# A change to a kernel

A Trainium2 kernel in Tile. Each change is traced through the code before it is run; then its result is given, and at the end why.

## The inputs

The reference program's inputs, by name, type and shape:

~~~text
L0_attn_x: float32 [1, 2048, 128]
L0_attn_w_down_q: float32 [64, 128]
L0_attn_w_down_kv: float32 [64, 128]
L0_attn_w_up_q: float32 [1024, 64]
L0_attn_w_up_k: float32 [1024, 64]
L0_attn_w_up_v: float32 [1024, 64]
L0_attn_w_out: float32 [128, 1024]
L0_attn_ln_scale: float32 [128]
L0_attn_ln_bias: float32 [128]
L0_ffn_Wg: float32 [16, 128]
L0_ffn_W1: float32 [16, 128, 128]
L0_ffn_b1: float32 [16, 128]
L0_ffn_W2: float32 [16, 128, 128]
L0_ffn_b2: float32 [16, 128]
L0_ffn_W3: float32 [16, 128, 128]
L0_ffn_b3: float32 [16, 128]
L1_attn_W_dkv: float32 [128, 32]
L1_attn_W_uk: float32 [32, 512]
L1_attn_W_uv: float32 [32, 512]
L1_attn_W_dq: float32 [128, 64]
L1_attn_W_uq: float32 [64, 512]
L1_attn_W_qr: float32 [64, 256]
L1_attn_W_kr: float32 [128, 32]
L1_attn_W_out: float32 [512, 128]
L1_attn_idx_wq: float32 [128, 256]
L1_attn_idx_wk: float32 [128, 64]
L1_attn_idx_w: float32 [4]
L1_attn_raw_delta: float32 [16]
L1_ffn_t_emb: float32 [4, 128]
L1_ffn_sw1: float32 [128, 256]
L1_ffn_sb1: float32 [256]
L1_ffn_sw3: float32 [128, 256]
L1_ffn_sb3: float32 [256]
L1_ffn_sw2: float32 [256, 128]
L1_ffn_sb2: float32 [128]
L1_ffn_w1: float32 [8, 128, 128]
L1_ffn_b1: float32 [8, 128]
L1_ffn_w2: float32 [8, 128, 128]
L1_ffn_b2: float32 [8, 128]
~~~

## The kernel

This version passes the check below. Parts that the changes do not touch are left out, as marked.

~~~python
from contextlib import ExitStack
import concourse.bass as bass
import concourse.tile as tile
from concourse import bass_utils, mybir
from concourse.masks import make_identity
F32 = mybir.dt.float32
U32 = mybir.dt.uint32
BF16 = mybir.dt.bfloat16
AF = mybir.ActivationFunctionType
ALU = mybir.AluOpType
AX = mybir.AxisListType
PSUM = bass.MemoryType.PSUM
DRAM = bass.MemoryType.DRAM
P = 128
T = 2048
NT = T // P
C = 128
EPS = 1e-5
NH0, DH0 = 16, 64
NE0, NG0 = 16, 4
NH1, RK, LW = 8, 32, 64
DC1 = 32
SCALE1 = (64 + 32) ** -0.5
GONE = -3.39e38
AHEAD = -3.0e38
NK = 80 + 128
NE1 = 8
CHOSEN = [((11 * r) % NE1, (11 * r + 7919) % NE1) for r in range(8)]
NA = 2 * NT + 1
URGENT = 500
PACE = (1.0, 1.1, 1.2, 1.2)
def bcast(ap, axis, n):
    shape = list(ap.shape)
    return ap.unsqueeze(axis).to_broadcast(shape[:axis] + [n] + shape[axis:])
def rsqrt(nc, pool, v, tag):
    shape = list(v.shape)
    g = pool.tile(shape, U32, tag=tag + "g", name=tag + "g")
    r = pool.tile(shape, F32, tag=tag + "r", name=tag + "r")
    w = pool.tile(shape, F32, tag=tag + "w", name=tag + "w")
    nc.vector.tensor_scalar(g, v.bitcast(U32), 1, None, ALU.logical_shift_right)
    nc.vector.tensor_scalar(r.bitcast(U32), g, -1.0, 1597463007.0, ALU.mult, ALU.add)
    for _ in range(4):
        nc.vector.tensor_tensor(w, r, r, ALU.mult)
        nc.vector.scalar_tensor_tensor(w, w, -0.5, v, ALU.mult, ALU.mult)
        nc.vector.scalar_tensor_tensor(r, w, 1.5, r, ALU.add, ALU.mult)
    return r
def layernorm(nc, pool, src, dst, tag):
    nt = src.shape[1]
    st = pool.tile([P, nt, 6], F32, tag=tag + "st", name=tag + "st")
    mv = pool.tile([P, nt, 2], F32, tag=tag + "mv", name=tag + "mv")
    for n in range(nt):
        nc.vector.bn_stats(st[:, n, :], src[:, n, :])
        nc.vector.bn_aggr(mv[:, n, :], st[:, n, :])
    v = pool.tile([P, nt], F32, tag=tag + "v", name=tag + "v")
    nc.vector.tensor_scalar(v, mv[:, :, 1], EPS, None, ALU.add)
    r = rsqrt(nc, pool, v, tag)
    for n in range(nt):
        nc.vector.tensor_scalar(
            dst[:, n, :], src[:, n, :], mv[:, n, 0:1], r[:, n : n + 1], ALU.subtract, ALU.mult
        )
def softplus(nc, pool, out, src, one, tag):
    a = pool.tile(list(out.shape), F32, tag=tag + "a", name=tag + "a", bufs=1)
    nc.scalar.activation(a, src, AF.Abs)
    nc.scalar.activation(a, a, AF.Exp, scale=-1.0)
    nc.scalar.activation(a, a, AF.Ln, bias=one)
    nc.vector.scalar_tensor_tensor(out, src, 0.0, a, ALU.max, ALU.add)
def rotate(nc, eng, pool, out1, out2, mu, cos, sin, tag, bufs=None, keep=None):
    shape = list(mu.shape)
    c = pool.tile(shape, F32, tag=tag + "c", name=tag + "c", bufs=bufs)
    s = pool.tile(shape, F32, tag=tag + "s", name=tag + "s", bufs=bufs)
    first = eng.tensor_tensor(c, mu, bcast(cos, 2, 2), ALU.mult)
    if keep is not None:
        keep(first)
    second = eng.tensor_tensor(s, mu, bcast(sin, 2, 2), ALU.mult)
    if keep is not None:
        keep(second)
    eng.tensor_tensor(out1, c[:, :, 0, :], s[:, :, 1, :], ALU.subtract)
    eng.tensor_tensor(out2, s[:, :, 0, :], c[:, :, 1, :], ALU.add)
class Program:
    def __init__(self, ctx, tc, a, out):
        self.ctx, self.tc, self.nc, self.a, self.out = ctx, tc, tc.nc, a, out
        nc = self.nc
        self.cp = ctx.enter_context(tc.tile_pool(name="const", bufs=1))
        self.dp = ctx.enter_context(tc.tile_pool(name="dram", bufs=1, space=DRAM))
        self.ps_s = ctx.enter_context(tc.tile_pool(name="ps", bufs=5, space=PSUM))
        self.ps_o = ctx.enter_context(tc.tile_pool(name="po", bufs=1, space=PSUM))
        self.ps_x = ctx.enter_context(tc.tile_pool(name="px", bufs=2, space=PSUM))
        self.ident = self.cp.tile([P, P], F32, tag="ident", name="ident")
        make_identity(nc, self.ident)
        self.one = self.cp.tile([P, 1], F32, tag="one", name="one")
        nc.vector.memset(self.one, 1.0)
        self.w = {}
    def load(self, name, shape, pool=None):
        t = (pool or self.cp).tile(shape, F32, tag=name, name=name + "_sb")
        self.nc.sync.dma_start(t, self.a[name])
        self.w[name] = t
        return t
    def bank(self, name):
        return self.ps_s.tile([P, 512], F32, tag="ps", name=name)
    def x(self, name, shape=(P, 4, P), dtype=F32):
        return self.ps_x.tile(list(shape), dtype, tag="x", name=name)
    def transposed(self, src, dst, name):
        pt = self.x(name)
        for j in range(4):
            self.nc.tensor.transpose(pt[:, j, :], src[:, j, :], self.ident)
        self.nc.scalar.copy(dst, pt.rearrange("p a b -> p (a b)"))
    def prologue(self):
        tc, nc, a, ident = self.tc, self.nc, self.a, self.ident
        self.xr = [self.cp.tile([P, 4, C], F32, tag=f"xr{g}", name=f"xr{g}") for g in range(4)]
# ... lines 110 to 112 left out
        wp = self.ctx.enter_context(tc.tile_pool(name="a_w", bufs=1))
        self.keys = ExitStack()
        kp = self.keys.enter_context(tc.tile_pool(name="a_k", bufs=1, side="right"))
        prep = ExitStack()
        pp = prep.enter_context(tc.tile_pool(name="a_prep", bufs=1, side="right"))
        wd = self.load("wd", [P, 256], pp)
        lsb = self.load("lsb", [P, 2], pp)
        self.wk = self.load("wuk", [P, 1024], kp)
        self.cs_k = kp.tile([P, 2, T], F32, tag="csk", name="csk")
        for g in range(4):
            cols = slice(512 * g, 512 * g + 512)
            nc.sync.dma_start(self.cs_k[:, :, cols], a["cs0"][:, :, cols])
        self.wq = self.load("wuq", [P, 1024], wp)
        wv = self.load("wuv", [P, 8, 64], pp)
        wo = self.load("wo", [P, 8, 128], pp)
        self.onesb = wp.tile([P, P], BF16, tag="onesb", name="onesb")
        nc.vector.memset(self.onesb, 1.0)
        self.identb = wp.tile([P, P], BF16, tag="identb", name="identb")
        nc.vector.tensor_copy(self.identb, ident)
        self.msps = []
        for i in range(2):
            msp = wp.tile([P, 4, 2, 64], BF16, tag=f"msp{i}", name=f"msp{i}")
            nc.vector.memset(msp, 0.0)
            self.msps.append(msp)
        hT = pp.tile([P, T], F32, tag="hT", name="hT")
        self.cq = wp.tile([P, T], F32, tag="cqd", name="cqd")
        self.ck = kp.tile([P, T], F32, tag="ckd", name="ckd")
        self.ckv = wp.tile([P, NT, 64], F32, tag="ckv", name="ckv")
        for g in range(4):
            cols = slice(512 * g, 512 * g + 512)
            xn = pp.tile([P, 4, C], F32, tag="xn", name=f"xn{g}", bufs=2)
            layernorm(nc, pp, self.xr[g], xn, "ln0")
            nc.gpsimd.tensor_tensor(self.xr[g], self.xr[g], xn, ALU.add)
            hn = pp.tile([P, 4, C], F32, tag="hn", name=f"hn{g}", bufs=2)
# ... lines 147 to 153 left out
            for i, t in ((0, self.ck), (1, self.cq)):
                ps = self.bank(f"ps_c{g}_{i}")
                nc.tensor.matmul(ps, wd[:, 128 - 128 * i : 256 - 128 * i], hT[:, cols], start=True, stop=True)
                nc.scalar.activation(t[:, cols], ps, AF.Copy, scale=DH0**-0.5 if i else 1.0)
            pc = self.x(f"ps_ckv{g}", [P, 4, 64])
            for j in range(4):
                n = 4 * g + j
                nc.tensor.matmul(pc[:, j, :], hT[:, n * P : n * P + P], wd[:, 128:192], start=True, stop=True)
            nc.scalar.copy(self.ckv[:, 4 * g : 4 * g + 4, :], pc)
        self.wvo = wp.tile([P, 8, C], F32, tag="wvo", name="wvo")
        for par in range(2):
            rows = slice(64 * par, 64 * par + 64)
            for h in range(2):
                pv = self.x(f"ps_vo{par}_{h}")
                for j in range(4):
                    pr = 4 * h + j
                    nc.tensor.matmul(pv[rows, j, :], wv[rows, pr, :], wo[rows, pr, :], start=True, stop=True)
                nc.vector.tensor_copy(self.wvo[rows, 4 * h : 4 * h + 4, :], pv[rows, :, :])
        self.tables(pp)
        prep.close()
        self.kd = [self.dp.tile([P, T], F32, tag=f"kd{pr}", name=f"kd{pr}") for pr in range(8)]
        self.kst = kp
        self.qk = self.ctx.enter_context(tc.tile_pool(name="a_qk", bufs=3))
        self.ep = self.ctx.enter_context(tc.tile_pool(name="a_e", bufs=7))
        self.am = self.ctx.enter_context(tc.tile_pool(name="a_sm", bufs=2))
        self.qs, self.ms, self.mrows, self.pos = {}, {}, {}, {}
        self.rs, self.outs, self.pts, self.kcs, self.csq = {}, {}, {}, {}, {}
    UNITS = [(pr, g) for g in range(4) for pr in range(8)]
    HALVES = (slice(0, 64), slice(64, P))
    def rope(self, pr, which, g):
        nc = self.nc
        cols = slice(512 * g, 512 * g + 512)
        if which == "q":
            src, w = self.cq, self.wq
            if g not in self.csq:
                self.csq[g] = self.qk.tile([P, 2, 512], F32, tag="csq", name=f"csq{g}", bufs=1)
                nc.sync.dma_start(self.csq[g], self.a["cs0"][:, :, cols])
            cs = self.csq[g]
            dst = self.qs[(pr, g)] = self.qk.tile([P, 512], F32, tag="q", name=f"q{pr}_{g}", bufs=4)
        else:
            src, w, cs = self.ck, self.wk, self.cs_k[:, :, cols]
            dst = self.kst.tile([P, 512], F32, tag="kst", name=f"kst{pr}_{g}", bufs=2)
        ps = [self.bank(f"ps_{which}{pr}_{g}_{i}") for i in range(2)]
        for i, rows in enumerate(self.HALVES):
            nc.tensor.matmul(ps[i], w[rows, 128 * pr : 128 * pr + 128], src[rows, cols], start=True, stop=True)
        t = self.ep.tile([P, 2, 512], F32, tag="e", name=f"t_{which}{pr}_{g}")
        for i in range(2):
            nc.vector.tensor_tensor(t[:, i, :], ps[i], cs[:, i, :], ALU.mult)
        nc.gpsimd.tensor_tensor(dst, t[:, 0, :], t[:, 1, :], ALU.add)
        if which == "k":
            nc.sync.dma_start(self.kd[pr][:, cols], dst)
    def keys_of(self, u, c, side):
        pr = self.UNITS[u][0]
        t = self.kcs[(u, c, side)] = self.qk.tile([P, 512], F32, tag="k" + side, name=f"k{side}{u}_{c}")
        self.nc.sync.dma_start(t, self.kd[pr][:, 512 * c : 512 * c + 512])
    def by_query(self, u, i):
        nc = self.nc
        kc, qt = divmod(i, 4)
        if i == 0:
            self.ms[u] = [self.am.tile([P, 4, 4, 2], F32, tag=f"mx{k}", name=f"mx{k}_{u}") for k in range(2)]
        q, k = self.qs[self.UNITS[u]], self.kcs[(u, kc, "a")]
        ps = [self.bank(f"pa{u}_{i}_{h}") for h in range(2)]
# ... lines 216 to 218 left out
        with self.tc.high_priority(URGENT):
            for h in range(2):
                at = (slice(None), qt, kc, slice(h, h + 1))
                nc.vector.tensor_reduce(mx[at], ps[h], axis=AX.X, op=ALU.max, negate=True)
                junk = self.am.tile([P, 512], BF16, tag="junk", name=f"junk{u}_{i}_{h}")
                nc.scalar.activation(junk, ps[h], AF.Exp, bias=mx[at], accum_out=su[at])
    def close(self, u):
        nc = self.nc
        mx, su = self.ms.pop(u)
        m = self.am.tile([P, 4, 2], F32, tag="m", name=f"m{u}")
        r = self.am.tile([P, 4, 2], F32, tag="r", name=f"r{u}")
        f = self.am.tile([P, 4, 4, 2], F32, tag="f", name=f"f{u}")
        rs = self.rs[u] = self.am.tile([P, 4, 2], F32, tag="rs", name=f"rs{u}", bufs=4)
        msp = self.msps[u % 2]
        nc.vector.tensor_reduce(m, mx.rearrange("p q c h -> p q h c"), axis=AX.X, op=ALU.min)
        nc.vector.tensor_copy(msp[:, :, :, 0], m)
        nc.vector.tensor_tensor(r, m, msp[:, :, :, 0], ALU.subtract)
        nc.vector.tensor_copy(msp[:, :, :, 1], r)
        nc.vector.tensor_tensor(msp[:, :, :, 2], r, msp[:, :, :, 1], ALU.subtract)
        nc.vector.tensor_tensor(f, bcast(m, 2, 4), mx, ALU.subtract)
        nc.scalar.activation(f, f, AF.Exp)
        nc.vector.tensor_tensor(f, f, su, ALU.mult)
        nc.vector.tensor_reduce(rs, f.rearrange("p q c h -> p q h c"), axis=AX.X, op=ALU.add)
        nc.vector.reciprocal(rs, rs)
    def turn(self, u):
        nc = self.nc
        pm = self.x(f"pt{u}", dtype=BF16)
        for qt in range(4):
            nc.tensor.transpose(
                pm[:, qt, :], self.msps[u % 2][:, qt, :, :].rearrange("p a b -> p (a b)"), self.identb
            )
        self.mrows[u] = self.am.tile([P, 512], BF16, tag="mrow", name=f"mrow{u}")
        nc.scalar.copy(self.mrows[u], pm.rearrange("p a b -> p (a b)"))
    def by_key(self, u, kb):
# ... lines 253 to 255 left out
        ps = [self.bank(f"pb{u}_{kb}_{h}") for h in range(2)]
# ... lines 257 to 260 left out
        e = self.pts[(u, kb)] = self.ep.tile([P, 2, 512], F32, tag="e", name=f"e{u}_{kb}")
# ... lines 262 to 264 left out
    def mean(self, u, kb):
        nc = self.nc
        if kb == 0:
            self.pos[u] = self.ps_o.tile([P, 512], F32, tag="po", name=f"po{u}")
# ... lines 269 to 273 left out
        if kb == NT - 1:
            o = self.outs[u] = self.am.tile([P, 512], F32, tag="o", name=f"o{u}", bufs=1)
# ... lines 276 to 278 left out
    def project(self, u, h):
        nc = self.nc
        pr, g = self.UNITS[u]
        o, rows = self.outs[u], self.HALVES[h]
        pm = self.x(f"pp{u}_{h}")
        for j in range(4):
            nc.tensor.matmul(pm[:, j, :], o[rows, P * j : P * j + P], self.wvo[rows, pr, :], start=True, stop=True)
        xr = self.xr[g]
        for j in range(4):
            nc.vector.scalar_tensor_tensor(
                xr[:, j, :], pm[:, j, :], self.rs[u][:, j, h : h + 1], xr[:, j, :], ALU.mult, ALU.add
            )
    def run(self):
# ... lines 292 to 295 left out
        NU = len(self.UNITS)
        BEHIND = 5
        for c in range(2):
            self.keys_of(0, c, "a")
        stream, owed, pace = None, 0.0, 0.0
        def advance(us):
            nonlocal stream, owed
            if stream is None:
                return
            owed += us * pace
            while owed > 0 and stream is not None:
                cost = next(stream, None)
                if cost is None:
                    stream = None
                else:
                    owed -= cost
        with self.tc.manual_schedule(engines={mybir.EngineType.SP}):
            for s in range(4 * NU + BEHIND + 5):
# ... lines 314 to 327 left out
                for half in range(2):
                    pair = range(2 * half, 2 * half + 2)
                    for i in pair:
                        if 0 <= ub < NU:
                            self.by_key(ub, 4 * jb + i)
                        advance(1.0)
                    for i in pair:
                        if u < NU:
                            self.by_query(u, 4 * j + i)
                        advance(1.0)
                    if half == 1 and u < NU and j == 3:
                        self.close(u)
                    if half == 1 and j == 0 and 0 <= u - 1 < NU:
                        self.turn(u - 1)
                    for i in pair:
                        if 0 <= um < NU:
                            self.mean(um, 4 * jm + i)
                    advance(2.0)
                    if jm == 1 and 0 <= um - 1 < NU:
                        self.project(um - 1, half)
                if jm == 1 and 0 <= um - 1 < NU:
                    self.outs.pop(um - 1)
                    if um % 8 == 0:
                        if stream is not None:
                            for _ in stream:
                                pass
                        stream, owed, pace = self.follow(um // 8 - 1), 0.0, PACE[um // 8 - 1]
        if stream is not None:
            for _ in stream:
                pass
    def tables(self, pp):
        tc, nc, w = self.tc, self.nc, self.w
        for name, shape in (
            ("wg", [P, NE0]), ("b13", [P, 2, NE0]), ("b2", [P, 512]), ("first4", [P, 4, 4]),
            ("first16", [P, 16, 16]), ("wck", [P, 64]), ("wdq1", [P, 64]), ("iwq", [P, 256]),
            ("iwk", [P, 128]), ("iw", [P, 4]), ("vmask", [P, 2, P]), ("sb", [P, 5]),
            ("eb", [P, 2, 2, 8]),
        ):
            self.load(name, shape)
        for name, shape in (
            ("wuqT", [P, 4, 64]), ("wukT", [P, 4, 32]), ("wuvT", [P, 4, 32]), ("wout", [P, 4, C]),
            ("rd", [P, 16]), ("tab1", [P, 2, NA, 16]), ("smask", [P, 2, 2, NK]),
        ):
            self.load(name, shape, pp)
        self.smask = self.cp.tile([P, 2, 2, NK], BF16, tag="smask_b", name="smask_b")
        nc.vector.tensor_copy(self.smask, w["smask"])
        wq = self.wq1 = self.cp.tile([64, NH1, 64], F32, tag="wq1", name="wq1")
        nc.sync.dma_start(wq[:, :, 32:64], self.a["wqr"])
        self.hb = self.cp.tile([P, NE0 + 2], F32, tag="hb", name="hb")
        nc.vector.tensor_scalar(self.hb[:, 0:NE0], w["b13"][:, 0, :], 0.5, None, ALU.mult)
        nc.vector.tensor_scalar(self.hb[:, NE0:], w["sb"][:, 0:2], 0.5, None, ALU.mult)
        half = self.cp.tile([P, 1], F32, tag="half", name="half")
        nc.vector.tensor_scalar(half, w["sb"][:, 4:5], 0.5, None, ALU.mult)
        self.ob = self.cp.tile([P, 8], F32, tag="ob", name="ob")
        nc.vector.tensor_tensor(self.ob, w["eb"][:, 1, 0, :], w["eb"][:, 1, 1, :], ALU.add)
        nc.vector.tensor_scalar(self.ob, self.ob, 0.25, half, ALU.mult, ALU.add)
        PI = 3.14159265358979
        LIM = 3.141592
        sg = pp.tile([P, 16], F32, tag="sg", name="sg")
        nc.scalar.activation(sg, w["rd"], AF.Sigmoid)
        ar = pp.tile([P, 2, 16], F32, tag="ar", name="ar")
# ... lines 389 to 391 left out
        sd = pp.tile([P, 2, 16], F32, tag="sd", name="sd")
        nc.scalar.activation(sd, ar, AF.Sin)
        cd = pp.tile([P, 16], F32, tag="cd", name="cd")
        nc.vector.tensor_tensor(cd, sd[:, 1, :], sd[:, 1, :], ALU.mult)
        nc.vector.tensor_scalar(cd, cd, -2.0, 1.0, ALU.mult, ALU.add)
        cs = self.cs = self.cp.tile([P, 2, NA, 16], F32, tag="cs", name="cs")
        tab = w["tab1"]
        tt = [pp.tile([P, 2, NA, 16], F32, tag=f"tt{i}", name=f"tt{i}") for i in range(2)]
# ... lines 400 to 406 left out
        wvo = self.wvo1 = self.cp.tile([32, NH1, C], F32, tag="wvo1", name="wvo1")
        for par in range(2):
            rows = slice(64 * par, 64 * par + 64)
            pa = self.x(f"pa{par}", [64, 4, 32])
            for j in range(4):
                nc.tensor.matmul(pa[:, j, :], w["wuqT"][rows, j, :], w["wukT"][rows, j, :], start=True, stop=True)
            nc.vector.tensor_copy(wq.rearrange("p (j b) d -> p j b d", b=2)[:, :, par, 0:32], pa)
            pv = self.x(f"pv{par}", [32, 4, C])
            for j in range(4):
                nc.tensor.matmul(pv[:, j, :], w["wuvT"][rows, j, :], w["wout"][rows, j, :], start=True, stop=True)
            nc.vector.tensor_copy(wvo.rearrange("p (j b) c -> p j b c", b=2)[:, :, par, :], pv)
        self.table = self.dp.tile([T, 64], F32, tag="table", name="table")
        self.kT = self.cp.tile([P, T], F32, tag="kT", name="kT")
        self.kiT = self.cp.tile([P, T], F32, tag="kiT", name="kiT")
    def follow(self, g):
        for stage in (self.experts0, self.attention1, self.experts1):
            with ExitStack() as sc:
                yield from stage(sc, g)
    def weights(self, pool, i, name):
        t = pool.tile([P, 3, P], F32, tag="wx", name=name)
        self.nc.sync.dma_start(t, self.a["wx"][:, i])
        return t
    def experts0(self, sc, g):
        nc, w, xr = self.nc, self.w, self.xr[g]
        sm = sc.enter_context(self.tc.tile_pool(name="b_sm", bufs=1, side="right"))
        hp = sc.enter_context(self.tc.tile_pool(name="b_h", bufs=2, side="right"))
        wp = sc.enter_context(self.tc.tile_pool(name="b_w", bufs=4, side="right"))
        wx = [self.weights(wp, e, f"wb{g}_{e}") for e in range(2)]
        xn = sm.tile([P, 4, C], F32, tag="xn", name=f"xn1_{g}")
        layernorm(nc, sm, xr, xn, "ln1")
        yield 5.0
        xT = sm.tile([P, 512], F32, tag="xT", name=f"xT1_{g}")
        self.transposed(xn, xT, f"pt1_{g}")
        yield 2.0
        pg = self.x(f"pg{g}", [P, 4, NE0])
        for j in range(4):
            nc.tensor.matmul(pg[:, j, :], xT[:, j * P : j * P + P], w["wg"], start=True, stop=True)
        s = sm.tile([P, 4, NE0], F32, tag="s", name=f"gs{g}")
        nc.vector.tensor_scalar(s, pg, -87.0, None, ALU.max)
        nc.scalar.activation(s, s, AF.Exp, scale=-1.0)
        yield 2.0
        nc.vector.tensor_scalar(s, s, 1.0, None, ALU.add)
        nc.vector.reciprocal(s, s)
        def below(v, n, first, k, tag):
            shape = [P, 4, n, n]
            gt = sm.tile(shape, F32, tag="gt", name=f"gt{tag}{g}")
            eq = sm.tile(shape, F32, tag="eq", name=f"eq{tag}{g}")
            nc.vector.tensor_tensor(gt, bcast(v, 2, n), bcast(v, 3, n), ALU.is_gt)
            nc.vector.tensor_tensor(eq, bcast(v, 2, n), bcast(v, 3, n), ALU.is_equal)
            ff = bcast(first.rearrange("p a b -> p (a b)"), 1, 4)
            e2 = eq.rearrange("p t a b -> p t (a b)")
            nc.vector.tensor_tensor(e2, e2, ff, ALU.mult)
            nc.vector.tensor_tensor(gt, gt, eq, ALU.add)
            rank = sm.tile([P, 4, n], F32, tag="rank" + tag, name=f"rank{tag}{g}")
            nc.vector.tensor_reduce(rank, gt, axis=AX.X, op=ALU.add)
            nc.vector.tensor_scalar(rank, rank, float(k) - 0.5, None, ALU.is_lt)
            return rank
        gm = sm.tile([P, 4, NG0], F32, tag="gm", name=f"gm{g}")
        sg = s.rearrange("p t (g e) -> p t g e", g=NG0)
# ... lines 466 to 468 left out
        goff = sm.tile([P, 4, NG0], F32, tag="goff", name=f"goff{g}")
        nc.vector.tensor_scalar(goff, gsel, 1.0, None, ALU.subtract)
        ms = sm.tile([P, 4, NE0], F32, tag="ms", name=f"ms{g}")
        msg = ms.rearrange("p t (g e) -> p t g e", g=NG0)
        nc.vector.tensor_tensor(msg, sg, bcast(gsel, 3, 4), ALU.mult)
        nc.vector.tensor_tensor(msg, msg, bcast(goff, 3, 4), ALU.add)
        esel = below(ms, NE0, w["first16"], 4, "e")
        yield 7.0
        we = sm.tile([P, 4, 32], F32, tag="we", name=f"we{g}")
        wh = sm.tile([P, 4, NE0], F32, tag="wh", name=f"wh{g}")
        nc.vector.memset(we, 0.0)
        nc.vector.tensor_tensor(we[:, :, 0:NE0], s, esel, ALU.mult)
        ws = sm.tile([P, 4], F32, tag="ws", name=f"ws{g}")
        wr = sm.tile([P, 4], F32, tag="wr", name=f"wr{g}")
        nc.vector.tensor_reduce(ws, we[:, :, 0:NE0], axis=AX.X, op=ALU.add)
        nc.vector.reciprocal(wr, ws)
        nc.vector.tensor_scalar(wr, wr, 2.5, None, ALU.mult)
        nc.vector.tensor_tensor(we[:, :, 0:NE0], we[:, :, 0:NE0], bcast(wr, 2, NE0), ALU.mult)
        nc.vector.tensor_scalar(wh, we[:, :, 0:NE0], 0.5, None, ALU.mult)
        yield 2.0
        pt = self.x(f"ptw{g}", [P, P])
        nc.tensor.transpose(pt, we.rearrange("p a b -> p (a b)"), self.ident)
        wt = sm.tile([P, P], F32, tag="wt", name=f"wt{g}")
        nc.scalar.copy(wt, pt)
        yield 1.0
        pb = self.x(f"pb2_{g}")
        nc.tensor.matmul(pb.rearrange("p a b -> p (a b)"), wt, w["b2"], start=True, stop=True)
        nc.vector.tensor_tensor(xr, xr, pb, ALU.add)
        yield 1.5
        hs = {}
        for e in range(NE0 + 1):
            if e < NE0:
                if e + 2 < NE0:
                    wx.append(self.weights(wp, e + 2, f"wb{g}_{e + 2}"))
                hs[e] = self.hidden(hp, wx[e], xT, w["b13"][:, 0, e : e + 1], self.hb[:, e : e + 1], w["b13"][:, 1, e : e + 1], f"b{g}_{e}")
                yield 2.0
            if e > 0:
                h = hs.pop(e - 1)
                py = self.x(f"py{g}_{e}")
                for j in range(4):
                    nc.tensor.matmul(py[:, j, :], h[:, j * P : j * P + P], wx[e - 1][:, 2, :], start=True, stop=True)
                yield 1.0
                for j in range(4):
# ... lines 512 to 515 left out
    def hidden(self, pool, wx, xT, b1, hb1, b3, name):
        nc = self.nc
        p1, p3 = self.x("p1" + name, [P, 512]), self.x("p3" + name, [P, 512])
        nc.tensor.matmul(p1, wx[:, 0, :], xT, start=True, stop=True)
        nc.tensor.matmul(p3, wx[:, 1, :], xT, start=True, stop=True)
        th = pool.tile([P, 512], F32, tag="th", name="th" + name)
        z = pool.tile([P, 512], F32, tag="z", name="z" + name)
        nc.scalar.activation(th, p1, AF.Tanh, scale=0.5, bias=hb1)
        nc.scalar.activation(z, p1, AF.Identity, bias=b1)
        h = pool.tile([P, 512], F32, tag="h", name="h" + name)
        nc.vector.scalar_tensor_tensor(h, th, 1.0, z, ALU.add, ALU.mult)
        nc.vector.scalar_tensor_tensor(h, p3, b3, h, ALU.add, ALU.mult)
        return h
    def attention1(self, sc, g):
# ... lines 530 to 532 left out
        st = sc.enter_context(tc.tile_pool(name="c_st", bufs=1, side="right"))
        cols = slice(512 * g, 512 * g + 512)
        cqT = st.tile([64, 512], F32, tag="cqT", name=f"cqT1_{g}")
        qiT = [st.tile([P, 512], F32, tag=f"qiT{i}", name=f"qiT{g}_{i}") for i in range(2)]
        with ExitStack() as prep:
            pp = prep.enter_context(tc.tile_pool(name="c_prep", bufs=1, side="right"))
            xn = pp.tile([P, 4, C], F32, tag="xn", name=f"xn2_{g}")
            layernorm(nc, pp, xr, xn, "ln2")
            yield 5.0
            xT = pp.tile([P, 512], F32, tag="xT", name=f"xT2_{g}")
# ... lines 543 to 547 left out
            kg = pp.tile([P, 4, 64], F32, tag="kg", name=f"kg{g}")
# ... lines 549 to 554 left out
            ):
                m = 64 if i == 3 else P
                pm = self.x(f"pm1_{g}_{i}", [P, 512])
                nc.tensor.matmul(pm[:m, :], wt, xT, start=True, stop=True)
                o, s = dst, pm[:m, :]
                if i in (1, 2):
# ... lines 561 to 564 left out
            kl = pp.tile([P, 4, 2, 64], F32, tag="kl", name=f"kl{g}")
# ... lines 566 to 576 left out
            nc.scalar.copy(kT[:, cols], pt.rearrange("p a b -> p (a b)"))
            yield 1.0
        sm = sc.enter_context(tc.tile_pool(name="c_sm", bufs=2, side="right"))
        gathers = []
        def pay(us):
            for _ in range(min(len(gathers), max(1, round(us / 1.8)))):
                gathers.pop(0)()
            return us
        def index_scores(n):
            width = 64 + 128 * n
            q = slice(P * (n % 4), P * (n % 4) + P)
            v = sm.tile([P, T - 64], F32, tag="v", name=f"v{n}", bufs=1)
            for lo in range(0, width, 512):
                hi = min(lo + 512, width)
                for h in range(4):
                    rows = slice(64 * (h % 2), 64 * (h % 2) + 64)
                    pi = self.x(f"pi{n}_{lo}_{h}", [P, 512])
                    nc.tensor.matmul(pi[:, : hi - lo], qiT[h // 2][rows, q], kiT[rows, lo:hi], start=True, stop=True)
                    if h == 0:
                        nc.vector.tensor_scalar(v[:, lo:hi], pi[:, : hi - lo], 0.0, w["iw"][:, 0:1], ALU.max, ALU.mult)
                    else:
                        rl = sm.tile([P, 512], F32, tag="rl", name=f"rl{n}_{lo}_{h}")
                        nc.scalar.activation(rl[:, : hi - lo], pi[:, : hi - lo], AF.Relu)
                        nc.vector.scalar_tensor_tensor(
                            v[:, lo:hi], rl[:, : hi - lo], w["iw"][:, h : h + 1], v[:, lo:hi], ALU.mult, ALU.add
                        )
                    if h % 2 == 1:
                        yield pay(2.0)
            vmask = w["vmask"]
            if n == 0:
                nc.vector.tensor_tensor(v[:, 0:64], v[:, 0:64], vmask[:, 1, 0:64], ALU.min)
                nc.vector.tensor_copy(v[:, 64:128], vmask[:, 1, 64:128])
                width = P
            else:
                nc.vector.tensor_tensor(v[:, width - P : width], v[:, width - P : width], vmask[:, 0, :], ALU.min)
            self.v = v[:, 0:width]
        def choose(n):
            v = self.v
            us = v.shape[1] / 950 + 0.1
            ix = sm.tile([P, RK], U32, tag="ix", name=f"ix{n}")
            ixT = sm.tile([P, RK], U32, tag="ixT", name=f"ixT{n}")
            kv = sm.tile([P, RK, 64], F32, tag="kv", name=f"kv{n}")
            for r in range(RK // 8):
                m8 = sm.tile([P, 8], F32, tag="m8", name=f"m8_{n}_{r}")
                nc.vector.max(m8, v)
                yield pay(us)
                nc.vector.max_index(ix[:, 8 * r : 8 * r + 8], m8, v)
                yield pay(us)
                if r < RK // 8 - 1:
                    nc.vector.match_replace(v, m8, v, GONE)
                    yield pay(us)
            nc.vector.transpose(ixT, ix)
            def gather(g):
                def go():
                    tc.keep_in_program_order(
                        nc.gpsimd.indirect_dma_start(
                            out=kv[:, 2 * (g % 16) + g // 16, :], out_offset=None, in_=table[0 : P * (n + 1), :],
                            in_offset=bass.IndirectOffsetOnAxis(ap=ixT[:, g : g + 1], axis=0),
                        )
                    )
                return go
            assert not gathers
            gathers.extend(gather(g) for g in range(32))
            cl = sm.tile([80, 8, 32], F32, tag="cl", name=f"cl{n}", bufs=2)
            for i in range(8):
                lo = max(n * P + 16 * i - 64, 0)
                nc.sync.dma_start(cl[:, i, :], table[lo : lo + 80, 0:32])
            self.kv, self.cl = kv, cl
        def queries(n):
            pq = self.x(f"pq{n}", [P, NH1, 64])
            q = slice(P * (n % 4), P * (n % 4) + P)
            nc.tensor.matmul(
                pq.rearrange("p a b -> p (a b)"), cqT[:, q], self.wq1.rearrange("p a b -> p (a b)"),
                start=True, stop=True,
            )
            qq = [
                sm.tile([P, 1024], F32, tag="w4", name=f"qq{n}_{i}").rearrange("p (h b d) -> p h b d", h=NH1, b=2)
                for i in range(2)
            ]
            mu = sm.tile([P, NH1, 32], F32, tag="mu", name=f"mu{n}", bufs=1)
            for i in range(2):
                nc.scalar.copy(qq[i][:, :, 0, 0:32], pq[:, :, 0:32])
            softplus(nc, sm, mu, pq[:, :, 32:64], self.one, "spq")
            yield pay(3.0)
            m4 = mu.rearrange("p h (a b) -> p h a b", a=2)
            for i, at in ((0, n), (1, NT + n)):
                q = qq[i][:, :, 0, :]
                rotate(
                    nc, nc.vector, sm, q[:, :, 32:48], q[:, :, 48:64], m4,
                    bcast(cs[:, 0, at, :], 1, NH1), bcast(cs[:, 1, at, :], 1, NH1), "rq", 1,
                )
                nc.scalar.copy(qq[i][:, :, 1, :], q)
                yield pay(1.5)
            qT = []
            for i in range(2):
                t = sm.tile([P, P, NH1], F32, tag=f"qT{i}", name=f"qT{n}_{i}", bufs=1)
                for h in range(2):
                    pt = self.x(f"ptq{n}_{i}_{h}")
                    for j in range(4):
                        nc.tensor.transpose(
                            pt[:, j, :], qq[i][:, 4 * h + j, :, :].rearrange("p a b -> p (a b)"), ident
                        )
                    nc.scalar.copy(t[:, :, 4 * h : 4 * h + 4], pt.rearrange("p h q -> p q h"))
                    yield pay(1.0)
                qT.append(t.rearrange("p q h -> p (q h)"))
            self.qT = qT
        def attend(n, kv, cl, qs, ql):
            for i in range(2):
                half = kv[:, 16 * i : 16 * i + 16, 32:64]
                rotate(
                    nc, nc.vector, sm, half[:, :, 0:16], half[:, :, 16:32],
                    half.rearrange("p r (a b) -> p r a b", a=2),
                    bcast(cs[:, 0, 2 * NT, :], 1, 16), bcast(cs[:, 1, 2 * NT, :], 1, 16), "rg", 1,
                    tc.keep_in_program_order,
                )
                yield pay(2.0)
            kr = sm.tile([P, 16, P], F32, tag="w8", name=f"kr{n}", bufs=1)
            for q in range(4):
                pt = self.x(f"ptr{n}_{q}")
                for j in range(4):
                    s = 2 * (4 * q + j)
                    nc.tensor.transpose(pt[:, j, :], kv[:, s : s + 2, :].rearrange("p a b -> p (a b)"), ident)
                nc.scalar.copy(kr[:, 4 * q : 4 * q + 4, :], pt)
                yield pay(0.8)
            e = sm.tile([P, 8, NK], F32, tag="e1", name=f"e1_{n}", bufs=1)
            mx = sm.tile([P, 8], F32, tag="mx", name=f"mx1_{n}")
            su = sm.tile([P, 8], F32, tag="su", name=f"su1_{n}")
            ri = sm.tile([P, 8], F32, tag="ri", name=f"ri1_{n}")
            for b in range(4):
# ... lines 706 to 712 left out
                for c in range(2):
                    i = 2 * b + c
                    lo = max(n * P + 16 * i - 64, 0)
                    nc.tensor.matmul(
                        pl[:, c, 0:80], ql[rows, i * P : i * P + P], kT[rows, lo : lo + 80], start=False, stop=False
                    )
                for c in range(2):
                    for j in range(4):
                        gr = 4 * (2 * b + c) + j
                        nc.tensor.matmul(
                            pl[32 * j : 32 * j + 32, c, 80:NK], qs[rows, 32 * gr : 32 * gr + 32],
                            kr[rows, gr % 16, :], start=False, stop=(c == 1),
                        )
                yield pay(1.0)
                m2 = mx[:, 2 * b : 2 * b + 2]
                nc.vector.tensor_reduce(m2, pl, axis=AX.X, op=ALU.max)
                nc.vector.tensor_scalar(m2, m2, -SCALE1, None, ALU.mult)
                for c in range(2):
                    i = 2 * b + c
                    nc.scalar.activation(
                        e[:, i, :], pl[:, c, :], AF.Exp, scale=SCALE1, bias=mx[:, i : i + 1],
                        accum_out=su[:, i : i + 1],
                    )
                yield pay(1.5)
            nc.vector.reciprocal(ri, su)
            nc.vector.tensor_tensor(e, e, bcast(ri, 2, NK), ALU.mult)
            yield pay(2.0)
            eT = sm.tile([P, 16, P], F32, tag="w8", name=f"eT{n}", bufs=1).rearrange("p (k i) q -> p k i q", k=2)
            for k, (lo, hi) in enumerate(((0, 80), (80, NK))):
                for h in range(2):
                    pt = self.x(f"pte{n}_{k}_{h}")
                    for j in range(4):
                        nc.tensor.transpose(pt[: hi - lo, j, :], e[:, 4 * h + j, lo:hi], ident)
                    nc.scalar.copy(eT[: hi - lo, k, 4 * h : 4 * h + 4, :], pt[: hi - lo])
                    yield pay(0.8)
            po = self.x(f"po1_{n}", [P, 2, P])
            for c in range(2):
                for q in range(4):
                    i = 2 * q + c
                    nc.tensor.matmul(
                        po[32 * q : 32 * q + 32, c, :], cl[:, i, :], eT[0:80, 0, i, :], start=True, stop=False
                    )
                for j in range(4):
                    for q in range(4):
                        i = 2 * q + c
                        gr = 4 * i + j
                        nc.tensor.matmul(
                            po[32 * q : 32 * q + 32, c, 32 * j : 32 * j + 32], kv[:, 2 * (gr % 16) + gr // 16, 0:32],
                            eT[:, 1, i, 32 * j : 32 * j + 32], start=False, stop=(j == 3),
                        )
                yield pay(1.0)
            lt = sm.tile([P, 1024], F32, tag="w4", name=f"lt{n}")[0:32].rearrange("p (h q) -> p h q", h=NH1)
            for q in range(4):
                nc.scalar.copy(
                    lt[:, :, 32 * q : 32 * q + 32],
                    po[32 * q : 32 * q + 32].rearrange("p c (t h) -> p h (c t)", h=NH1),
                )
            yield pay(1.5)
            pj = self.x(f"pj{n}", [P, C])
            for h in range(NH1):
                nc.tensor.matmul(pj, lt[:, h, :], self.wvo1[:, h, :], start=(h == 0), stop=(h == NH1 - 1))
            nc.vector.tensor_tensor(xr[:, n % 4, :], xr[:, n % 4, :], pj, ALU.add)
            yield pay(2.0)
        pending = None
        for n in range(4 * g, 4 * g + 4):
            yield from index_scores(n)
            while gathers:
                yield pay(1.8)
            yield from choose(n)
            if pending is not None:
                yield from attend(*pending)
            yield from queries(n)
            pending = (n, self.kv, self.cl, *self.qT)
        while gathers:
            yield pay(1.8)
        yield from attend(*pending)
    def experts1(self, sc, g):
        nc, w, xr = self.nc, self.w, self.xr[g]
        sm = sc.enter_context(self.tc.tile_pool(name="d_sm", bufs=1, side="right"))
        wp = sc.enter_context(self.tc.tile_pool(name="d_w", bufs=10, side="right"))
        wx = [self.weights(wp, NE0 + i, f"wd{g}_{i}") for i in range(10)]
        xn = sm.tile([P, 4, C], F32, tag="xn", name=f"xn3_{g}")
        layernorm(nc, sm, xr, xn, "ln3")
        yield 5.0
        xT = sm.tile([P, 8, 64], F32, tag="xT", name=f"xT3_{g}")
        pt = self.x(f"pt3_{g}")
        for j in range(4):
            nc.tensor.transpose(pt[:, j, :], xn[:, j, :], self.ident)
        nc.scalar.copy(
            xT.rearrange("p r j -> p j r"), pt.rearrange("p a b -> p (a b)").rearrange("p (j r) -> p j r", r=8)
        )
        xf = xT.rearrange("p r j -> p (r j)")
        yield 2.0
        hs = []
        for m in range(2):
            hs.append(
                self.hidden(
                    sm, wx[m], xf, w["sb"][:, m : m + 1], self.hb[:, NE0 + m : NE0 + m + 1],
                    w["sb"][:, 2 + m : 3 + m], f"d{g}_{m}",
                )
            )
            yield 3.0
        he = []
        for k in range(2):
            ph = self.x(f"ph{g}_{k}", [P, 8, 64])
            for r in range(8):
                nc.tensor.matmul(ph[:, r, :], wx[2 + CHOSEN[r][k]][:, 0, :], xT[:, r, :], start=True, stop=True)
            t = sm.tile([P, 8, 64], F32, tag=f"ge{k}", name=f"ge{g}_{k}")
            nc.vector.tensor_tensor(t, ph, bcast(w["eb"][:, 0, k, :], 2, 64), ALU.add)
            nc.scalar.activation(t, t, AF.Gelu)
            he.append(t)
            yield 3.0
        py = self.x(f"pyd{g}", [P, 8, 64])
        for m in range(2):
            nc.tensor.matmul(
                py.rearrange("p r j -> p (r j)"), wx[m][:, 2, :], hs[m], start=(m == 0), stop=False
            )
        for r in range(8):
            for k in range(2):
                nc.tensor.matmul(
                    py[:, r, :], wx[2 + CHOSEN[r][k]][:, 1, :], he[k][:, r, :], start=False,
                    stop=(r == 7 and k == 1),
                )
        yT = sm.tile([P, 64, 8], F32, tag="yT", name=f"yT{g}")
        nc.vector.scalar_tensor_tensor(
            yT.rearrange("p j r -> p r j"), py, 0.25, bcast(self.ob, 2, 64), ALU.mult, ALU.add
        )
        yield 4.0
        yf = yT.rearrange("p j r -> p (j r)")
        pt = self.x(f"pty{g}")
        for j in range(4):
            nc.tensor.transpose(pt[:, j, :], yf[:, j * P : j * P + P], self.ident)
        o = sm.tile([P, 4, C], F32, tag="o", name=f"o{g}")
        nc.vector.tensor_tensor(o, xr, pt, ALU.add)
        nc.sync.dma_start(self.out.rearrange("(n p) c -> p n c", p=P)[:, 4 * g : 4 * g + 4, :], o)
        yield 3.0
def tile_kernel(tc, a, out):
    with ExitStack() as ctx:
        Program(ctx, tc, a, out).run()
def layouts(i):
# ... lines 853 to 871 left out
    c["cs0"] = np.tile(np.stack([cs, sg], axis=1), (2, 1, 1)).astype(f)
    c["wg"] = i["L0_ffn_Wg"].T
    wx = np.zeros((P, NE0 + 2 + NE1, 3, 128), f)
# ... lines 875 to 888 left out
        before = (np.arange(n)[None, :] < np.arange(n)[:, None]).astype(f)
# ... lines 890 to 892 left out
    def pairs(m):
        return m.reshape(4, P, m.shape[1]).transpose(1, 0, 2)
# ... lines 895 to 905 left out
    first = np.maximum(t - (LW - 1), 0)
    at = np.concatenate(
        [
            t.reshape(NT, P).T,
            (t + first).reshape(NT, P).T,
            (LW + np.arange(P) % RK)[:, None],
        ],
# ... lines 913 to 919 left out
    first = np.where(j < 64, np.where(j <= q - 64, -GONE, GONE), np.where(j > q, AHEAD, GONE))
# ... lines 921 to 939 left out
def kernel(**inputs):
# ... lines 941 to 946 left out
    aps = {
        k: nc.dram_tensor(f"in_{k}", v.shape, mybir.dt.from_np(v.dtype), kind="ExternalInput").ap()
        for k, v in arrays.items()
    }
    out = nc.dram_tensor("out_0", (T, C), F32, kind="ExternalOutput").ap()
# ... lines 952 to 956 left out
~~~

## The check

Each version is built for the chip and then run in the instruction-level simulator with its race detector on. The run must end, and the outputs must be finite and agree with the reference within bounds. A version can fail by a data race, a semaphore race, a deadlock, NaN or inf, wrong values, a read of memory that it has not written, or a refusal by the build. The simulator fills memory that was never written with NaN and refuses most reads of bytes that still belong to an earlier tile. Tile gives a tile its slot at its first write; tiles of one tag take their slots in the order in which the code first writes them, while other ready work may be reordered; a deadlock over slots is found when the kernel is built. The race detector takes semaphore waits and drains, with what follows from them, as order. Queue order serves between TensorE's matmuls and transposes, except in the row-tile case below; on another engine it does not order a compute instruction's write after an earlier compute instruction's read, whatever the distance. It also counts as data races, when nothing orders them, two engines on one PSUM bank and 32-partition quadrant, reads included; two matmuls from different row tiles of one tiling mode into one bank and quadrant; and two Pool instructions in which different Q7 cores both read or both write the same 16 partitions, the cores being counted from each operand's start partition. A wait on an engine's compute instruction covers its earlier compute instructions. Most reads of SBUF or PSUM bytes last written under another tensor's name are refused, padding included.

## Change 1, to the kernel above

~~~diff
--- before.py
+++ after.py
@@ -1,3 +1,4 @@
+import itertools
 from contextlib import ExitStack
 import concourse.bass as bass
 import concourse.tile as tile
@@ -85,6 +86,9 @@
         self.ps_s = ctx.enter_context(tc.tile_pool(name="ps", bufs=5, space=PSUM))
         self.ps_o = ctx.enter_context(tc.tile_pool(name="po", bufs=1, space=PSUM))
         self.ps_x = ctx.enter_context(tc.tile_pool(name="px", bufs=2, space=PSUM))
+        s, o, x = (self.ps_s, "ps"), (self.ps_o, "po"), (self.ps_x, "x")
+        self.all_banks = itertools.cycle((s, x, s, o, s, x, s, s))
+        self.alone = False
         self.ident = self.cp.tile([P, P], F32, tag="ident", name="ident")
         make_identity(nc, self.ident)
         self.one = self.cp.tile([P, 1], F32, tag="one", name="one")
@@ -98,7 +102,10 @@
     def bank(self, name):
         return self.ps_s.tile([P, 512], F32, tag="ps", name=name)
     def x(self, name, shape=(P, 4, P), dtype=F32):
-        return self.ps_x.tile(list(shape), dtype, tag="x", name=name)
+        pool, tag = self.ps_x, "x"
+        if self.alone:
+            pool, tag = next(self.all_banks)
+        return pool.tile(list(shape), dtype, tag=tag, name=name)
     def transposed(self, src, dst, name):
         pt = self.x(name)
         for j in range(4):
@@ -173,9 +180,10 @@
         prep.close()
         self.kd = [self.dp.tile([P, T], F32, tag=f"kd{pr}", name=f"kd{pr}") for pr in range(8)]
         self.kst = kp
-        self.qk = self.ctx.enter_context(tc.tile_pool(name="a_qk", bufs=3))
-        self.ep = self.ctx.enter_context(tc.tile_pool(name="a_e", bufs=7))
-        self.am = self.ctx.enter_context(tc.tile_pool(name="a_sm", bufs=2))
+        self.first = ExitStack()
+        self.qk = self.first.enter_context(tc.tile_pool(name="a_qk", bufs=3))
+        self.ep = self.first.enter_context(tc.tile_pool(name="a_e", bufs=7))
+        self.am = self.first.enter_context(tc.tile_pool(name="a_sm", bufs=2))
         self.qs, self.ms, self.mrows, self.pos = {}, {}, {}, {}
         self.rs, self.outs, self.pts, self.kcs, self.csq = {}, {}, {}, {}, {}
     UNITS = [(pr, g) for g in range(4) for pr in range(8)]
@@ -351,10 +359,13 @@
                         if stream is not None:
                             for _ in stream:
                                 pass
-                        stream, owed, pace = self.follow(um // 8 - 1), 0.0, PACE[um // 8 - 1]
-        if stream is not None:
-            for _ in stream:
-                pass
+                        stream, owed = None, 0.0
+                        if um < NU:
+                            stream, pace = self.follow(um // 8 - 1), PACE[um // 8 - 1]
+        self.first.close()
+        self.alone = True
+        for _ in self.follow(3):
+            pass
     def tables(self, pp):
         tc, nc, w = self.tc, self.nc, self.w
         for name, shape in (
@@ -429,15 +440,23 @@
     def experts0(self, sc, g):
         nc, w, xr = self.nc, self.w, self.xr[g]
         sm = sc.enter_context(self.tc.tile_pool(name="b_sm", bufs=1, side="right"))
-        hp = sc.enter_context(self.tc.tile_pool(name="b_h", bufs=2, side="right"))
-        wp = sc.enter_context(self.tc.tile_pool(name="b_w", bufs=4, side="right"))
-        wx = [self.weights(wp, e, f"wb{g}_{e}") for e in range(2)]
+        ahead = 4 if self.alone else 0
+        hp = sc.enter_context(self.tc.tile_pool(name="b_h", bufs=2 + ahead, side="right"))
+        wp = sc.enter_context(self.tc.tile_pool(name="b_w", bufs=4 + ahead, side="right"))
+        wx = [self.weights(wp, e, f"wb{g}_{e}") for e in range(2 + ahead)]
         xn = sm.tile([P, 4, C], F32, tag="xn", name=f"xn1_{g}")
         layernorm(nc, sm, xr, xn, "ln1")
         yield 5.0
         xT = sm.tile([P, 512], F32, tag="xT", name=f"xT1_{g}")
         self.transposed(xn, xT, f"pt1_{g}")
         yield 2.0
+        def hidden(e):
+            hs[e] = self.hidden(
+                hp, wx[e], xT, w["b13"][:, 0, e : e + 1], self.hb[:, e : e + 1], w["b13"][:, 1, e : e + 1], f"b{g}_{e}"
+            )
+        hs = {}
+        for e in range(ahead):
+            hidden(e)
         pg = self.x(f"pg{g}", [P, 4, NE0])
         for j in range(4):
             nc.tensor.matmul(pg[:, j, :], xT[:, j * P : j * P + P], w["wg"], start=True, stop=True)
@@ -495,12 +514,11 @@
         nc.tensor.matmul(pb.rearrange("p a b -> p (a b)"), wt, w["b2"], start=True, stop=True)
         nc.vector.tensor_tensor(xr, xr, pb, ALU.add)
         yield 1.5
-        hs = {}
         for e in range(NE0 + 1):
-            if e < NE0:
-                if e + 2 < NE0:
-                    wx.append(self.weights(wp, e + 2, f"wb{g}_{e + 2}"))
-                hs[e] = self.hidden(hp, wx[e], xT, w["b13"][:, 0, e : e + 1], self.hb[:, e : e + 1], w["b13"][:, 1, e : e + 1], f"b{g}_{e}")
+            if e + ahead < NE0:
+                if e + ahead + 2 < NE0:
+                    wx.append(self.weights(wp, e + ahead + 2, f"wb{g}_{e + ahead + 2}"))
+                hidden(e + ahead)
                 yield 2.0
             if e > 0:
                 h = hs.pop(e - 1)
@@ -577,7 +595,7 @@
             nc.scalar.copy(kT[:, cols], pt.rearrange("p a b -> p (a b)"))
             yield 1.0
         sm = sc.enter_context(tc.tile_pool(name="c_sm", bufs=2, side="right"))
-        gathers = []
+        gathers, vs, chosen, qTs = [], {}, {}, {}
         def pay(us):
             for _ in range(min(len(gathers), max(1, round(us / 1.8)))):
                 gathers.pop(0)()
@@ -585,7 +603,7 @@
         def index_scores(n):
             width = 64 + 128 * n
             q = slice(P * (n % 4), P * (n % 4) + P)
-            v = sm.tile([P, T - 64], F32, tag="v", name=f"v{n}", bufs=1)
+            v = sm.tile([P, T - 64], F32, tag="v", name=f"v{n}", bufs=2 if self.alone else 1)
             for lo in range(0, width, 512):
                 hi = min(lo + 512, width)
                 for h in range(4):
@@ -609,13 +627,13 @@
                 width = P
             else:
                 nc.vector.tensor_tensor(v[:, width - P : width], v[:, width - P : width], vmask[:, 0, :], ALU.min)
-            self.v = v[:, 0:width]
+            vs[n] = v[:, 0:width]
         def choose(n):
-            v = self.v
+            v = vs.pop(n)
             us = v.shape[1] / 950 + 0.1
             ix = sm.tile([P, RK], U32, tag="ix", name=f"ix{n}")
             ixT = sm.tile([P, RK], U32, tag="ixT", name=f"ixT{n}")
-            kv = sm.tile([P, RK, 64], F32, tag="kv", name=f"kv{n}")
+            kv = sm.tile([P, RK, 64], F32, tag="kv", name=f"kv{n}", bufs=3 if self.alone else 2)
             for r in range(RK // 8):
                 m8 = sm.tile([P, 8], F32, tag="m8", name=f"m8_{n}_{r}")
                 nc.vector.max(m8, v)
@@ -637,11 +655,11 @@
                 return go
             assert not gathers
             gathers.extend(gather(g) for g in range(32))
-            cl = sm.tile([80, 8, 32], F32, tag="cl", name=f"cl{n}", bufs=2)
+            cl = sm.tile([80, 8, 32], F32, tag="cl", name=f"cl{n}", bufs=4 if self.alone else 2)
             for i in range(8):
                 lo = max(n * P + 16 * i - 64, 0)
                 nc.sync.dma_start(cl[:, i, :], table[lo : lo + 80, 0:32])
-            self.kv, self.cl = kv, cl
+            chosen[n] = kv, cl
         def queries(n):
             pq = self.x(f"pq{n}", [P, NH1, 64])
             q = slice(P * (n % 4), P * (n % 4) + P)
@@ -679,8 +697,9 @@
                     nc.scalar.copy(t[:, :, 4 * h : 4 * h + 4], pt.rearrange("p h q -> p q h"))
                     yield pay(1.0)
                 qT.append(t.rearrange("p q h -> p (q h)"))
-            self.qT = qT
-        def attend(n, kv, cl, qs, ql):
+            qTs[n] = qT
+        def attend(n):
+            (kv, cl), (qs, ql) = chosen.pop(n), qTs.pop(n)
             for i in range(2):
                 half = kv[:, 16 * i : 16 * i + 16, 32:64]
                 rotate(
@@ -735,7 +754,11 @@
                     )
                 yield pay(1.5)
             nc.vector.reciprocal(ri, su)
-            nc.vector.tensor_tensor(e, e, bcast(ri, 2, NK), ALU.mult)
+            if self.alone:
+                for i in range(8):
+                    nc.scalar.activation(e[:, i, :], e[:, i, :], AF.Copy, scale=ri[:, i : i + 1])
+            else:
+                nc.vector.tensor_tensor(e, e, bcast(ri, 2, NK), ALU.mult)
             yield pay(2.0)
             eT = sm.tile([P, 16, P], F32, tag="w8", name=f"eT{n}", bufs=1).rearrange("p (k i) q -> p k i q", k=2)
             for k, (lo, hi) in enumerate(((0, 80), (80, NK))):
@@ -773,19 +796,40 @@
                 nc.tensor.matmul(pj, lt[:, h, :], self.wvo1[:, h, :], start=(h == 0), stop=(h == NH1 - 1))
             nc.vector.tensor_tensor(xr[:, n % 4, :], xr[:, n % 4, :], pj, ALU.add)
             yield pay(2.0)
-        pending = None
-        for n in range(4 * g, 4 * g + 4):
-            yield from index_scores(n)
+        def flush():
             while gathers:
                 yield pay(1.8)
-            yield from choose(n)
-            if pending is not None:
-                yield from attend(*pending)
-            yield from queries(n)
-            pending = (n, self.kv, self.cl, *self.qT)
-        while gathers:
-            yield pay(1.8)
-        yield from attend(*pending)
+        def beside(first, *others):
+            rest = itertools.chain(*others)
+            for us in first:
+                yield us
+                yield next(rest, 0.0)
+            yield from rest
+        n = 4 * g
+        if self.alone:
+            yield from index_scores(n)
+            yield from beside(choose(n), index_scores(n + 1))
+            yield from flush()
+            yield from beside(choose(n + 1), index_scores(n + 2), queries(n))
+            yield from flush()
+            yield from beside(choose(n + 2), index_scores(n + 3), queries(n + 1))
+            yield from flush()
+            yield from beside(choose(n + 3), queries(n + 2), attend(n))
+            yield from flush()
+            yield from attend(n + 1)
+            yield from queries(n + 3)
+            yield from attend(n + 2)
+            yield from attend(n + 3)
+            return
+        for m in range(n, n + 4):
+            yield from index_scores(m)
+            yield from flush()
+            yield from choose(m)
+            if m > n:
+                yield from attend(m - 1)
+            yield from queries(m)
+        yield from flush()
+        yield from attend(n + 3)
     def experts1(self, sc, g):
         nc, w, xr = self.nc, self.w, self.xr[g]
         sm = sc.enter_context(self.tc.tile_pool(name="d_sm", bufs=1, side="right"))
~~~

### Trace

1. Hunks in order.
 - `itertools` is imported. `all_banks` cycles (s, x, s, o, s, x, s, s) over tags ps (5 slots), x (2), po (1), with the flag `alone`.
 - `x()` takes the next entry of that cycle when `alone` is set.
 - `a_qk`, `a_e`, `a_sm` move to a closable stack `first`.
 - `run` no longer starts `follow(3)` as a stream. It closes `first`, sets `alone`, then drains `follow(3)`.
 - `experts0`: `ahead` = 4 when alone. `b_h` has 6 bufs and `b_w` 8, and four `hidden` calls come early.
 - `attention1`: v bufs 2, kv 3, cl 4 when alone. Dicts `vs`, `chosen`, `qTs` replace the self attributes.
 - `attend`: the scaling of `e` goes to eight ScalarE Copy activations.
 - A new order with `flush` and `beside` is used when alone. The other branch keeps the old order.

2. Cycle against slots. The cycle names ps at places 0, 2, 4, 6, 7, x at 1 and 5, po at 3. That is 5 + 2 + 1 = 8, equal to the slots. All tags are one bank: 128x512 fp32 is 2 KiB, and the narrower shapes fit. The two tiles of `hidden`, p1 and p3, take neighbouring entries, and each is released after its readers. Nothing clashes here.

3. `run`. For um = 32 at jm = 1, the earlier stream is drained, `if um < NU` is false, and stream stays None. After the loop `self.first.close()` runs, then `follow(3)`. `project(31, ...)` is issued before `self.outs.pop(um - 1)`, so `rs` and `o` have had their last use before the close. Some lines of `run` are left out and are not relied upon.

4. `experts0` with ahead = 4. wx holds 6 weight tiles. Four `hidden` calls fill hs[0..3]. Trip e = 0 loads index 6 (`e + ahead + 2`) and makes hs[4]. Trip e = 1 loads index 7, makes hs[5] and consumes hs[0]. Trip e = 2 loads index 8, the ninth weight tile, which needs the slot of wx[0]. Its last reader is the py matmul of trip 1, earlier in the code. For h: hs[4] and hs[5] are the fifth and sixth, and hs[6] at trip 2 reuses hs[0]'s slot after trip 1. Trip e = 9 loads index 15 and makes hs[13]; e = 11 makes hs[15]; e = 12 and later skip creation. The th and z tags also have 6 bufs. The order is closed by `h = hs.pop(e - 1)` coming one trip before the reuse.

5. The Copy activation in `attend`: `scale=ri[:, i : i + 1]` is a [P, 1] fp32 SBUF operand. The Trainium skill's ScalarE page allows a per-partition pointer for scale, and ri is written by `reciprocal(ri, su)` just before. It is an in-place write at equal positions, legal for SBUF.

6. kv with 3 slots. kv(n+3) is first written by the gathers that `choose(n+3)` appends. That `choose` yields 3+3+3+2 = 11 times. Beside it, `queries(n+2)` yields 1+2+4 = 7, and `attend(n)` then gives 4: both rotates and two ptr steps. Could a kept-in-order gather of kv(n+3) precede a kept rotate of `attend(n)`, while waiting for kv(n)? No: the rotates are yields 8 and 9, before the gathers are appended. `attend(n)` can then finish and free kv(n). cl with 4 slots never wraps in a group.

7. v with 2 slots. `index_scores(n+2)` runs beside `choose(n+1)` and needs the slot of v(n), whose readers in `choose(n)` all come earlier. `vs.pop(n)` takes the right tile. The same holds for n+3 against n+1.

8. qT. The line in `queries` stays `t = sm.tile([P, P, NH1], F32, tag=f"qT{i}", name=f"qT{n}_{i}", bufs=1)`, one slot for qT0 and one for qT1. The old order put `attend(m - 1)` before `queries(m)`. The new alone order is queries(n), queries(n+1), queries(n+2), then attend(n). With n = 12: qT12 is read by the pl matmuls of `attend(12)` (`ql[rows, ...]`, `qs[rows, ...]`), for b up to 3. Those matmuls are written in the code after `queries(13)` and `queries(14)`. The first write of qT13_0 is `nc.scalar.copy(t[:, :, 4 * h : 4 * h + 4], ...)`, which needs qT12_0's slot, hence needs `attend(12)`'s last pl matmul.

9. Question: could the scheduler simply run `attend(12)` first, since its data do not depend on qT13? That works only if `attend(12)` can get its PSUM tiles, and tiles of one tag are first written in code order. Beside `choose(14)`, `index_scores(15)` gives 8 yields, and its banks come wholly before `queries(13)`. From there the calls of x() are, by index:
 - 0: pq13; 1 to 4: ptq13.
 - 5: pq14; 6 to 9: ptq14.
 - 10 to 13: ptr of `attend(12)`.
 `choose` takes no bank.

10. Tiles 1 to 4 can be released only by copies into qT13, which are blocked. Tiles 6 to 9 are released only by copies into qT14, behind qT13. Indices 1 to 8 name each of the eight cycle entries once, so together they claim all five ps, two x and one po. Only index 5 (pq14) is freed. Tile 9 repeats the entry of index 1 and may itself still be waiting.

11. The four ptr tiles take the entries of indices 2, 3, 4, 5. A ptr tile can get a slot only in the tag of index 5; every other tag has all its slots held by, or promised to, blocked ptq tiles.
 - If index 5 is ps, then entries 2 to 5 would all have to be ps. The cycle has at most three ps in a row (places 6, 7, 0), so one ptr asks for x or po and is stuck.
 - If index 5 is x or po, some entry of 2 to 4 is ps, because no three neighbours lack ps. All five ps slots are blocked.
 So in every phase of the cycle at least one ptr never gets a bank.

12. kr needs all four ptr copies (`nc.scalar.copy(kr[:, 4 * q : 4 * q + 4, :], pt)`), and each pl group reads kr in `kr[rows, gr % 16, :]`. The pl matmuls therefore never all run, qT12 is never released, and the copies into qT13 stay blocked. The cycle closes: ptr waits for a ptq bank, ptq waits for qT13's slot, qT13 waits for the pl matmuls, and these wait for ptr. The left-out lines of `attend` lie between kr and the pl matmuls and do not enter this chain.

13. Remaining places. The non-alone branch keeps queries(m) after attend(m-1), so groups 0 to 2 are as before. `experts1` adds only the bank rotation, each tile consumed in order.

14. Weighing. The single-slot qT under the reordered queries is certain in any schedule that keeps tag order, and it arises when slots are handed out at build time, before any simulated race or value. No other fault was found. The forecast is a deadlock over slots found by the build.

Verdict before the run: it deadlocks (chance of passing: 4 in 100).

### Result

The version deadlocked.

~~~text
DeadlockException: Deadlock detected!
Tile qT13_0_22031 (needed by I-22037, InstTensorCopy from kernel.py::697) is waiting for a slot of tag 'qT0' of pool 'c_sm' (bufs=1); all of that tag's slots are held by qT12_0_21781.
Tile qT13_1_22050 (needed by I-22056, InstTensorCopy from kernel.py::697) is waiting for a slot of tag 'qT1' of pool 'c_sm' (bufs=1); all of that tag's slots are held by qT12_1_21800.
Tile ptr12_0_22235 (needed by I-22236, InstMatmult from kernel.py::717) is waiting for a slot of tag 'ps' of pool 'ps' (bufs=5); all of that tag's slots are held by ptq13_0_1_22041, ptq13_1_1_22060, ptq14_0_0_22189, ptq14_0_1_22196, ptq14_1_0_22204.
Tile ptr12_1_22242 (needed by I-22243, InstMatmult from kernel.py::717) is waiting for a slot of tag 'po' of pool 'po' (bufs=1); all of that tag's slots are held by ptq13_1_0_22051.
Tile ptr12_3_22267 (needed by I-22268, InstMatmult from kernel.py::717) is waiting for a slot of tag 'x' of pool 'px' (bufs=2); all of that tag's slots are held by ptq13_0_0_22032, ptq14_1_1_22212.
Tile kv15_22155 (needed by I-22266, InstDMACopy from kernel.py::650) is waiting for a slot of tag 'kv' of pool 'c_sm' (bufs=3); all of that tag's slots are held by kv12_21457, kv13_21655, kv14_21905.
If the tiles on a line above must be live at the same time, raise bufs= for their tag or give some of them another tag.
  line 996, in kernel: with tile.TileContext(nc) as tc:
~~~

## Trying a fix

Step 8 found it. `qT13_0` and `qT13_1` wait on tags `qT0` and `qT1`, one slot each, held by `qT12_0` and `qT12_1`. The `ptr12` bank waits follow steps 10 to 12; `kv15` waits for `attend(12)`. Three sets are live, so three slots per tag are needed.

~~~diff
--- before.py
+++ after.py
@@ -688,5 +688,5 @@
             qT = []
             for i in range(2):
-                t = sm.tile([P, P, NH1], F32, tag=f"qT{i}", name=f"qT{n}_{i}", bufs=1)
+                t = sm.tile([P, P, NH1], F32, tag=f"qT{i}", name=f"qT{n}_{i}", bufs=3 if self.alone else 1)
                 for h in range(2):
                     pt = self.x(f"ptq{n}_{i}_{h}")
~~~

Queries 12, 13 and 14 each get their own pair, and `qT15` comes after `attend(12)`, so the copies that release the ptq banks no longer wait for pl matmuls written later in the code. The extra slots cost 16 KiB per partition, only when alone. `c_sm` then takes about 102 KiB, and the printed pools beside it about 71 KiB, under roughly 208. `kv15` still waits for `attend(12)`, which needs nothing behind it. Left-out lines and a hidden race remain the risk. Chance of passing: 86 in 100.

The patched version passed the check.

The run confirms that three slots per qT tag let the build finish and the check pass; the patched version was not run on a chip. The patch cures the fault, adds no order and keeps the change's new order, at 16 KiB more per partition. The forecast's "three slots per tag are needed" goes further than the run, which shows that three suffice; two were not tried. The forecast's "about 71 KiB" leaves out `a_k`, about 32 KiB in print, whose close is not printed; the run does not give the space total.

## Why change 1 failed

The deciding rule is in the stated check: a tile takes its slot at its first write, and tiles of one tag are first written in code order. Before the change, `queries(m)` stood after `attend(m - 1)`, so the last reads of one qT pair came before the next pair's first write in the code, and `bufs=1` was enough.

On a chip. The build stops while the instructions are being ordered, so no program exists and nothing reaches a chip.

The trace in hindsight. Steps 8 to 12 hold: step 8 found the cause, and steps 9 to 12 showed that running `attend(12)` first could not break the cycle.

The message fixes the phase that step 11 left open: ptq13_0_0 is in x, so index 5, pq14, is in x too. Step 10's tile 9, which "may itself still be waiting", is ptq14_1_1, and it had taken that x slot, so even ptr12_3 found none.

Step 6's "`attend(n)` can then finish" holds for kv alone, since step 12 blocks it through qT. The patched version keeps three kv slots and passes, so they suffice once qT is repaired.

To carry over. When producers are moved ahead of the consumer of an earlier tile, count the tiles of each tag live at once against its `bufs`. Then check whether the stalled producers also hold the PSUM slots which that consumer needs.
